# A change to a kernel

A Trainium2 kernel in raw Bass. Each change is traced through the code before it is run; then its result is given, and at the end why.

## The inputs

From the reference program:

~~~python
kernel_name = 'mk_gnn_preln_d2_gnn_r32_5d701c'
~~~

The reference program's inputs, by name, type and shape:

~~~text
x: float32 [3125, 160]
src: int32 [53125]
dst: int32 [53125]
edge_attr_16: float32 [53125, 16]
edge_attr_4: float32 [53125, 4]
node_vec1: float32 [3125, 1]
L0_gnn_gamma_s: float32 [64]
L0_gnn_beta_s: float32 [64]
L0_gnn_gamma_v: float32 [32]
L0_gnn_Ws_src: float32 [64, 64]
L0_gnn_Wv_src: float32 [32, 32]
L0_gnn_Ws_dst: float32 [64, 64]
L0_gnn_Wv_dst: float32 [32, 32]
L0_gnn_W_rbf: float32 [16, 224]
L0_gnn_W_alpha: float32 [96, 64]
L0_gnn_alpha_dot: float32 [1, 4, 16]
L0_gnn_Ws_val: float32 [96, 64]
L0_gnn_Wv_val: float32 [128, 32]
L0_gnn_Wg: float32 [64, 32]
L0_gnn_w2_ss: float32 [64]
L0_gnn_w2_sv: float32 [64]
L0_gnn_w2_vs: float32 [32]
L0_gnn_w2_vv0: float32 [32]
L0_gnn_w2_vv1: float32 [32]
L0_gnn_Ws_vlin: float32 [96, 64]
L0_gnn_Wv_vlin: float32 [128, 32]
L0_gnn_Wps: float32 [64, 64]
L0_gnn_Wpv: float32 [32, 32]
L1_gnn_wm000: float32 [64, 1, 64]
L1_gnn_wm011: float32 [64, 1, 32]
L1_gnn_wm101: float32 [32, 1, 32]
L1_gnn_wm110: float32 [32, 1, 64]
L1_gnn_lm0: float32 [64, 64]
L1_gnn_lm1: float32 [32, 32]
L1_gnn_wu000: float32 [64, 64, 64]
L1_gnn_wu011: float32 [64, 32, 32]
L1_gnn_wu101: float32 [32, 64, 32]
L1_gnn_wu110: float32 [32, 32, 64]
L1_gnn_lu0: float32 [64, 64]
L1_gnn_lu1: float32 [32, 32]
~~~

## The kernel

This version passes the check below. Parts that the changes do not touch are left out, as marked.

~~~python
from contextlib import ExitStack
import concourse.bass as bass
from concourse import mybir
F32 = mybir.dt.float32
BF16 = mybir.dt.bfloat16
I32 = mybir.dt.int32
ALU = mybir.AluOpType
ACT = mybir.ActivationFunctionType
AX = mybir.AxisListType
N, E = 3125, 53125
CS, CV = 64, 32
D = CS + 3 * CV
H = 4
# ... lines 14 to 17 left out
T = 4
# ... lines 19 to 28 left out
Q = 128
EP = 53248
GE = EP // (T * Q)
WE = T * Q
# ... lines 33 to 36 left out
Y_AT, R_AT, DST_AT, POS_AT, RANK_AT = 2, 6, 23, 24, 25
HI, LO = 49, 64
# ... lines 39 to 41 left out
O_BANK, F_BANK, L_BANK = 0, (1, 0, 1, 0), (5, 1, 0, 5, 0)
# ... lines 43 to 53 left out
        self.sem, self.per = sem, per
    def value(self, g, k=None):
        return g.number(self.per, self.per if k is None else k + 1)
class Ring:
    def __init__(self, sems, per):
        self.sems, self.per = sems, per
    def of(self, g):
        return self.sems[g.off % len(self.sems)]
    def value(self, g, k=None):
        n = len(self.sems)
        return g.i * (g.stride // n * self.per) + (g.off // n + 1) * self.per
class Group:
    def __init__(self, i, off, stride=2, end=G):
        self.i, self.off, self.stride, self.end = i, off, stride, end
        self.b = off % 2
    def back(self, n):
        return Group(self.i, self.off - n, self.stride, self.end)
    def ahead(self, n):
        return self.back(-n)
    def number(self, per, plus=0):
        return self.i * (self.stride * per) + (self.off * per + plus)
    def exists(self):
        return not (isinstance(self.i, int) and not 0 <= self.off < self.end)
def wait(eng, event, g, k=None):
    if not g.exists():
        return
    if isinstance(event, Ring):
        eng.wait_ge(event.of(g), event.value(g))
    else:
        eng.wait_ge(event.sem, event.value(g, k))
class Count:
    def __init__(self, sem, step=1):
        self.sem, self.step, self.n = sem, step, 0
    def __call__(self, ins):
        self.n += self.step
        ins.then_inc(self.sem, self.step)
        return self.n
    def wait(self, eng, n=None):
        eng.wait_ge(self.sem, self.n if n is None else n)
def build(nc, x, src, dst, edge4, edges, dst_at, w, out):
    ctx = ExitStack()
    with ctx:
# ... lines 96 to 99 left out
        def event(name, per=1):
# ... lines 101 to 109 left out
        in_order = dram("in_order", (EP, PAY))
        ranks = dram("ranks", (HI * LO,), I32)
# ... lines 112 to 114 left out
        ps = ctx.enter_context(nc.psum_tensor("ps", [128, 8, 512], F32))
        xs = sb("xs", [P, NT, D])
        hs = sb("hs", [P, NT, D])
        ident = sb("ident", [128, 128])
        before = sb("before", [128, 128])
        first_row = sb("first_row", [128, 128])
        places = sb("places", [128, 128])
        after = sb("after", [HI, HI])
# ... lines 123 to 127 left out
        cut = {"at": 0}
        def part(width, dt=F32):
            a = cut["at"]
            cut["at"] = a + width
            assert cut["at"] <= 42000, cut["at"]
            v = room[:, a:a + width]
            return v if dt == F32 else v.bitcast(dt)
# ... lines 135 to 170 left out
        local = [part(T * Q).rearrange("p (t e) -> p t e", t=T) for _ in range(2)]
# ... lines 172 to 179 left out
        b_step = part(128)[0:1]
        b_end = part(H * (TB + 1))[0:1].rearrange("p (h t) -> p h t", h=H)
        b_start = part(H * (TB + 1))[0:1].rearrange("p (h t) -> p h t", h=H)
        b_into = part(2 * H * TB)[0:1].rearrange("p (k c) -> p k c", k=2)
        b_rest = part(2 * H)[0:1].rearrange("p (k h) -> p k h", k=2)
        b_was = part(1)[0:1]
        b_carry = part(2 + H)
        b_max = part(128)
        b_rank0 = part(TB)
        b_prev0 = part(1)
        place = part(TB)
        hop = part(TB)
        rank0_i = part(TB, I32)
        edge_end = cut["at"]
        cut["at"] = w_at = max(node_end, edge_end)
        wl_all = part(5 * 128)
        wL = [wl_all[0:64, k * 128:(k + 1) * 128] for k in range(5)]
        wX0, wX4 = part(128), part(128)
        wV = [part(32) for _ in range(3)]
        wV4 = part(96)
        wG = part(96)
        wLr = part(H)
        wUg, wUs = part(UW), part(CS + CV)
        w2col = part(8)
# ... lines 204 to 211 stand in the diff
        n_rank_i = part(LO, I32)[0:HI]
        sort_at = cut["at"]
        cut["at"] = 0
        s_pay = [part(T * PAY).rearrange("p (t c) -> p t c", t=T) for _ in range(4)]
        s_hi = [part(T * HI).rearrange("p (t c) -> p t c", t=T) for _ in range(2)]
        s_lo = [part(T * LO).rearrange("p (t c) -> p t c", t=T) for _ in range(2)]
        s_hiT = [part(WE)[0:HI] for _ in range(2)]
# ... lines 219 to 225 stand in the diff
        cleared = sem("cleared")
        weights_loaded = Count(sem("weights_loaded"), 16)
        dve_step, pool_step = sem("dve_step"), sem("pool_step")
        weights_scaled = sem("weights_scaled")
        var_ready, std_ready = sem("var_ready"), sem("std_ready")
        consts_made = sem("consts_made")
        nn_ready = sem("nn_ready")
        nn_taken, nodes_turned, turned_kept = event("nn_taken"), event("nodes_turned", 2), event("turned_kept", 2)
        projected, projection_kept = event("projected"), event("projection_kept")
        tables_stored = sem("tables_stored")
        settled = [sem("pool_settled"), sem("sync_settled"), sem("tensor_settled")]
        dst_loaded = sem("dst_loaded")
        many_made, many_added = event("many_made", 2), event("many_added")
        totals_made, offsets_made, base_made = sem("totals_made"), sem("offsets_made"), sem("base_made")
        def settle(eng, k):
            eng.sem_inc(settled[k], 1)
        def fold(ap):
            return ap.rearrange("(p t) c -> p (t c)", p=P)
        src_v, dst_v = src.rearrange("(p t) -> p t", p=P), dst.rearrange("(p t) -> p t", p=P)
        y_v = fold(edge4)
        def norm(dve, dv, raw, res, c, root, relu, stat, tmp, var_ready, std_ready):
            bc = lambda k: stat[:, k, :].unsqueeze(2).broadcast_to([P, NT, c])
            dv(nc.vector.tensor_reduce(stat[:, 0, :], raw, AX.X, ALU.add))
            dv.wait(dve)
# ... lines 250 to 255 left out
            dv(nc.vector.tensor_reduce(stat[:, 2, :], tmp[:, :, 0:c], AX.X, ALU.add))
# ... lines 257 to 286 left out
        def turn(pe, j, tile, taken, turned, kept):
# ... lines 288 to 290 left out
            nc.tensor.transpose(ps[:, b, 0:P], tile[b][:, 0:128], ident[0:P, 0:P]).then_inc(turned.sem, 1)
            nc.tensor.transpose(ps[0:32, b, 128:128 + P], tile[b][:, 128:D], ident[0:P, 0:P]).then_inc(turned.sem, 1)
        def keep_turned(act, j, left, right, turned, kept, used):
# ... lines 294 to 296 left out
            nc.scalar.activation(left[b][:, 0:P], ps[:, b, 0:P], ACT.Copy).then_inc(kept.sem, 1)
            nc.scalar.activation(right[b][0:32, 0:P], ps[0:32, b, 128:128 + P], ACT.Copy).then_inc(kept.sem, 1)
# ... lines 299 to 304 left out
        with nc.Block() as block:
            @block.sync
            def _(sp):
# ... lines 308 to 365 left out
                sp.dma_start(ranks.rearrange("(p c) -> p c", p=HI), n_rank_i).then_inc(tables_stored, 16)
# ... lines 367 to 372 left out
            def _(pool):
# ... lines 374 to 376 left out
                nc.gpsimd.memset(wB, 0.0).then_inc(cleared, 1)
                nc.gpsimd.memset(ident[:, :], 0.0).then_inc(pool_step, 1)
                nc.gpsimd.memset(before[:, :], 1.0).then_inc(pool_step, 1)
                nc.gpsimd.memset(first_row[:, :], 1.0).then_inc(pool_step, 1)
                nc.gpsimd.memset(after[:, :], 1.0).then_inc(pool_step, 1)
                nc.gpsimd.memset(zero_row, 0.0).then_inc(consts_made, 1)
                nc.gpsimd.iota(pcol_i[:, :], pattern=[[0, 1]], base=N, channel_multiplier=1).then_inc(pool_step, 1)
                nc.gpsimd.iota(prow_i[:, :], pattern=[[0, 1]], base=0, channel_multiplier=1).then_inc(pool_step, 1)
                pool.wait_ge(pool_step, 7)
                nc.gpsimd.tensor_copy(places[:, :], places_i).then_inc(consts_made, 1)
                nc.gpsimd.tensor_copy(pcol[:, :], pcol_i[:, :]).then_inc(consts_made, 1)
                nc.gpsimd.tensor_copy(prow[:, :], prow_i[:, :]).then_inc(consts_made, 1)
                nc.gpsimd.affine_select(out=ident[:, :], in_=ident[:, :], compare_op=ALU.not_equal, fill=1.0,
                                        base=0, pattern=[[-1, 128]], channel_multiplier=1).then_inc(consts_made, 1)
                nc.gpsimd.affine_select(out=before[:, :], in_=before[:, :], compare_op=ALU.is_gt, fill=0.0,
                                        base=0, pattern=[[-1, 128]], channel_multiplier=1).then_inc(consts_made, 1)
                nc.gpsimd.affine_select(out=first_row[:, :], in_=first_row[:, :], compare_op=ALU.is_equal, fill=0.0,
                                        base=0, pattern=[[0, 128]], channel_multiplier=1).then_inc(consts_made, 1)
                nc.gpsimd.affine_select(out=after[:, :], in_=after[:, :], compare_op=ALU.is_gt, fill=0.0,
                                        base=0, pattern=[[1, HI]], channel_multiplier=-1).then_inc(consts_made, 1)
                pool.wait_ge(nn_ready, 4)
                take_tiles(pool, n_tile, nn, nn_taken, nodes_turned)
            @block.vector
            def _(dve):
# ... lines 401 to 406 stand in the diff
                dv.wait(dve)
                dv(nc.vector.tensor_scalar(cut_i, dst_i, 63, None, ALU.bitwise_and))
                dv.wait(dve)
                dv(nc.vector.tensor_copy(lo, cut_i))
                dv.wait(dve)
                def hots(c):
                    wait(dve, many_added, c.back(2))
                    v = many[c.b]
                    for o, at, n in ((v[:, 0:16 * HI], hi, HI), (v[:, 16 * HI:], lo, LO)):
                        nc.vector.tensor_tensor(o.rearrange("p (t c) -> p t c", t=16),
                                                at[:, bass.ds(c.number(16), 16)].unsqueeze(2).broadcast_to([Q, 16, n]),
                                                places[:, 0:n].unsqueeze(1).broadcast_to([Q, 16, n]),
                                                ALU.is_equal).then_inc(many_made.sem, 1)
# ... lines 420 to 426 stand in the diff
                for k, v in enumerate((n_hist, n_there)):
                    nc.vector.tensor_reduce(n_total[:, k:k + 1], v, AX.X, ALU.add).then_inc(totals_made, 1)
                    dv(nc.vector.tensor_tensor_scan(n_upto[:, k * LO:(k + 1) * LO], v, n_zero, 0.0, ALU.add, ALU.add))
                dve.wait_ge(offsets_made, 1)
                dv(nc.vector.tensor_copy(n_off, ps[0:HI, 5, 0:2]))
                dv.wait(dve)
                for k, v in enumerate((n_hist, n_there)):
# ... lines 434 to 439 stand in the diff
                nc.vector.tensor_scalar(n_rank, n_rank, float(NOWHERE), None, ALU.add).then_inc(base_made, 1)
                dve.wait_ge(base_made, 4)
                nc.vector.tensor_copy(n_rank_i, n_rank).then_inc(base_made, 1)
                dve.wait_ge(inputs_loaded, 64)
                norm(dve, dv, xs[:, :, :], hs[:, :, :], D, 1, True, stat, tmp, var_ready, std_ready)
                sn = stage[:, :, 0:CS]
                norm(dve, dv, hs[:, :, 0:CS], sn, CS, 2, False, stat, tmp, var_ready, std_ready)
                row = lambda a, b: gam[0:P, a:b].unsqueeze(1).broadcast_to([P, NT, b - a])
                dv(nc.vector.tensor_tensor(sn, sn, row(0, CS), ALU.mult))
                dv.wait(dve)
                nc.vector.tensor_tensor(nn[:, :, SC:SC + CS], sn, row(CS, 2 * CS), ALU.add).then_inc(nn_ready, 1)
                vec = hs[:, :, CS:D]
                dv(nc.vector.tensor_tensor(tmp[:, :, 0:3 * CV], vec, vec, ALU.mult))
                dv.wait(dve)
                dv(nc.vector.tensor_reduce(stat[:, 2, :], tmp[:, :, 0:3 * CV], AX.X, ALU.add))
                dv.wait(dve)
                nc.vector.tensor_scalar(stat[:, 3, :], stat[:, 2, :], 1.0 / CV, EPS, ALU.mult, ALU.add).then_inc(var_ready, 1)
                dve.wait_ge(std_ready, 3)
                dv(nc.vector.reciprocal(stat[:, 5, :], stat[:, 4, :]))
                dv.wait(dve)
                dv(nc.vector.tensor_tensor(tmp[:, :, 0:3 * CV], vec,
                                           stat[:, 5, :].unsqueeze(2).broadcast_to([P, NT, 3 * CV]), ALU.mult))
                dv.wait(dve)
                for o, i in to_rows(nn, tmp[:, :, 0:3 * CV]):
# ... lines 464 to 481 left out
                    for r, c, n, k, f in ((j, s_at, CS, 1, 0.5 * S3), (b, plus, CV, 2, 0.5 * S2), (a, minus, CV, 2, -0.5 * S2)):
                        mul(wUg[32 * r:32 * r + 32, at + c:at + c + n], w2col[32 * r:32 * r + 32, k:k + 1], f)
                for ins in sc:
                    ins.then_inc(weights_scaled, 1)
                dve.wait_ge(weights_scaled, len(sc))
            @block.scalar
            def _(act):
                for r in (1, 2, 3):
                    root_of(act, r)
                act.wait_ge(weights_loaded.sem, weights_loaded.n)
                def body(j, new, old):
                    g = j.back(1)
                    if new:
                        keep_turned(act, j, nA, nB, nodes_turned, turned_kept, projected)
                    if old:
                        wait(act, projected, g)
                        nc.scalar.activation(stage[:, bass.ds(g.number(1), 1), :], ps[0:P, 2 + g.b:3 + g.b, 0:2 * D],
                                             ACT.Copy).then_inc(projection_kept.sem, 1)
                node_steps(act, body)
            @block.tensor
            def _(pe):
                pe.wait_ge(consts_made, 8)
                def tally(c):
                    wait(pe, many_made, c)
# ... lines 506 to 514 stand in the diff
                pe.wait_ge(totals_made, 2)
                nc.tensor.matmul(ps[0:HI, 5, 0:2], after[:, :], n_total, start=True, stop=True).then_inc(offsets_made, 1)
                pe.wait_ge(nn_ready, 4)
                pe.wait_ge(weights_loaded.sem, weights_loaded.n)
                def body(j, new, old):
                    g = j.back(1)
                    if new:
                        turn(pe, j, n_tile, nn_taken, nodes_turned, turned_kept)
                    if old:
                        wait(pe, turned_kept, g)
                        wait(pe, projection_kept, g.back(2))
                        o = ps[0:P, 2 + g.b, 0:2 * D]
                        nc.tensor.matmul(o, nA[g.b][:, 0:P], wA, start=True, stop=True)
                        for a in (V2, D + V2):
                            ins = nc.tensor.matmul(o[:, a:a + CV], nB[g.b][0:32, 0:P], wB[0:32, a:a + CV],
                                                   start=False, stop=True, skip_group_check=True)
                        ins.then_inc(projected.sem, 1)
                node_steps(pe, body)
        def sort_steps(eng, body):
            for j in range(8):
                body(Group(0, j, 4, GE))
            with eng.Fori(0, (GE - 12) // 4) as i:
                for u in range(4):
                    body(Group(i, u + 8, 4, GE))
            for j in range(GE - 4, GE):
                body(Group(0, j, 4, GE))
        sort_ctx = ExitStack()
        sort_sems = []
        def sort_sem(name):
            sort_sems.append(sort_ctx.enter_context(nc.semaphore(name)))
            return sort_sems[-1]
        def sort_event(name, per=1):
            return Event(sort_sem(name), per)
        def sort_ring(name, n, per):
            return Ring([sort_sem(f"{name}_{k}") for k in range(n)], per)
        pays_loaded, pays_placed = sort_ring("pays_loaded", 4, 16), sort_ring("pays_placed", 4, 16 * T)
# ... lines 551 to 557 stand in the diff
        with nc.Block() as block:
            @block.sync
            def _(sp):
                rows_v = edges.rearrange("(p c) w -> p (c w)", p=Q)
                def body(g):
                    wait(sp, pays_placed, g.back(4))
                    sp.dma_start(s_pay[g.off % 4].rearrange("p t c -> p (t c)"),
                                 rows_v[:, bass.ds(g.number(T * PAY), T * PAY)]).then_inc(pays_loaded.of(g), 16)
                sort_steps(sp, body)
            @block.gpsimd
            def _(pool):
                def body(g):
                    q = g.off % 4
                    wait(pool, pos_made, g)
                    settle(pool, 0)
                    for t in range(T):
                        nc.gpsimd.indirect_dma_start(in_order, bass.IndirectOffsetOnAxis(ap=s_pos[q][:, t:t + 1], axis=0),
                                                     s_pay[q][:, t, :], None).then_inc(pays_placed.of(g), 16)
                sort_steps(pool, body)
                for j in range(GE - 4, GE):
                    wait(pool, pays_placed, Group(0, j, 4, GE))
            @block.vector
            def _(dve):
                def hots(n):
                    b = n.b
                    wait(dve, looked_up, n.back(2))
                    wait(dve, picked, n.back(2))
                    for o, at, c in ((s_hi[b], hi, HI), (s_lo[b], lo, LO)):
                        nc.vector.tensor_tensor(o, at[:, bass.ds(n.number(T), T)].unsqueeze(2).broadcast_to([Q, T, c]),
                                                places[:, 0:c].unsqueeze(1).broadcast_to([Q, T, c]),
                                                ALU.is_equal).then_inc(hots_made.sem, 1)
                def earlier(j):
                    b, q = j.b, j.off % 4
                    wait(dve, pays_loaded, j)
                    wait(dve, dst_turned, j)
                    wait(dve, early_counted, j.back(2))
                    for t in range(T):
                        nc.vector.scalar_tensor_tensor(s_early[b][:, t, :], ps[:, b, t * Q:(t + 1) * Q],
                                                       s_pay[q][:, t, DST_AT:DST_AT + 1], before[:, :],
                                                       ALU.is_equal, ALU.mult).then_inc(early_seen.sem, 1)
                def find(j):
                    b, q = j.b, j.off % 4
                    wait(dve, looked_up, j)
                    wait(dve, found, j.back(2))
                    nc.vector.tensor_tensor(s_pick[b], ps[:, 5 + b, :].rearrange("p (t k c) -> p t k c", t=T, k=2),
                                            s_lo[b].unsqueeze(2).broadcast_to([Q, T, 2, LO]), ALU.mult).then_inc(picked.sem, 1)
                    wait(dve, picked, j)
                    nc.vector.tensor_reduce(s_pay[q][:, :, POS_AT:POS_AT + 2], s_pick[b], AX.X, ALU.add).then_inc(found.sem, 1)
                    wait(dve, found, j)
                    wait(dve, early_counted, j)
                    nc.vector.tensor_tensor(s_pos[q], s_pay[q][:, :, POS_AT], s_cnt[b], ALU.add).then_inc(pos_made.sem, 1)
                def body(j):
                    if j.ahead(1).exists():
                        hots(j.ahead(1))
                    earlier(j)
                    find(j)
                hots(Group(0, 0, 4, GE))
                sort_steps(dve, body)
# ... lines 616 to 636 stand in the diff
                        nc.scalar.activation(s_early[b][:, t, :], s_early[b][:, t, :], ACT.Copy,
                                             accum_out=s_cnt[b][:, t:t + 1]).then_inc(early_counted.sem, 1)
                sort_steps(act, body)
            @block.tensor
# ... lines 641 to 648 stand in the diff
                    wait(pe, pays_loaded, j)
                    wait(pe, early_seen, j.back(2))
                    for t in range(T):
                        ins = tr(ps[:, b, t * Q:(t + 1) * Q], s_pay[q][:, t, DST_AT:DST_AT + 1].broadcast_to([Q, Q]), ident[:, :])
                    ins.then_inc(dst_turned.sem, 1)
                    wait(pe, hots_made, j)
                    wait(pe, hi_kept, j.back(2))
                    settle(pe, 2)
# ... lines 657 to 670 stand in the diff
            @block.sync
            def _(sp):
                for v in sort_sems:
                    sp.sem_clear(v)
        sort_ctx.close()
        places_cleared = sem("places_cleared")
        edges_loaded = ring("edges_loaded", 4, 16)
        nodes_gathered = pair("nodes_gathered", 2 * T * 16)
        outer_built = event("outer_built")
        feat_added, feat_dup = event("feat_added"), event("feat_dup", 2)
        outer_turned, outer_kept = event("outer_turned"), event("outer_kept")
        f_turned, f_kept = event("f_turned", 4), event("f_kept", 4)
        l_made, prod_made = event("l_made", 5), event("prod_made", 5)
        x_made, v_made, xv_kept = event("x_made"), event("v_made"), event("xv_kept", 3)
        g_made, tg_made, sg_made = event("g_made"), event("tg_made"), event("sg_made", 2)
        gv_made = event("gv_made")
        lg_made, lg_kept = event("lg_made"), event("lg_kept", 2)
        us_made, u_made, zeroed = event("us_made"), event("u_made", T), event("zeroed")
        t0_made, comb, folded = event("t0_made", 4 * T), event("comb", 4 * T), event("folded")
        vx_made, local_made = event("vx_made", 5), event("local_made")
        sm_made, rows_kept = event("sm_made", T), event("rows_kept", T)
        rows_stored = sem("rows_stored")
        spread, spread_kept = event("spread"), event("spread_kept", 3)
        scanned = event("scanned", 3)
# ... lines 695 to 709 left out
        def halves(j):
            return j.exists(), j.back(1).exists()
# ... lines 712 to 719 left out
        def batch_of(j):
            s = Group(j.i, j.off // 8 - 1, 1, NBATCH)
            return s if j.off % 8 == 0 and s.exists() else None
        def batch_in(k):
            return Group(k.i, k.off // 8, 1, NBATCH)
        with nc.Block() as block:
            @block.sync
            def _(sp):
                def load(g):
                    q = g.off % 4
# ... lines 730 to 732 left out
                    sp.dma_start(e_pay[q], in_order[bass.ds(g.number(WE), WE), :].rearrange("(t p) c -> p t c", p=Q)
                                 ).then_inc(edges_loaded.of(g), 16)
                def store(k):
# ... lines 736 to 738 left out
                    u = k.off % 8
                    at = [sp.value_load(rank0_i[0:1, T * u + t:T * u + t + 1], min_val=0, max_val=N) for t in range(T)]
                    for t in range(T):
                        wait(sp, rows_kept, k, t)
                        settle(sp, 1)
                        if t or k.back(1).exists():
                            sp.wait_ge(rows_stored, k.number(16 * T, 16 * t))
                            settle(sp, 1)
                        sp.dma_start(sums[bass.ds(at[t], Q), :], rows[(T * u + t) % 8]).then_inc(rows_stored, 16)
                for g in range(3):
                    load(Group(0, g, 8, GE))
                def body(j):
                    n, k = j.ahead(3), j.back(LAG)
                    if n.exists():
                        load(n)
                    if k.exists():
# ... lines 755 to 758 left out
            def _(pool):
# ... lines 760 to 769 left out
                def gather(g):
                    b, q = g.b, g.off % 4
# ... lines 772 to 781 left out
                def body(j):
                    n = j.ahead(2)
                    if n.exists():
# ... lines 785 to 787 left out
            def _(dve):
                def radial(g):
                    b, q = g.b, g.off % 4
                    wait(dve, edges_loaded, g)
                    wait(dve, outer_turned, g.back(2))
                    nc.vector.tensor_tensor(outer[b].rearrange("p t (c r) -> p t c r", c=4),
                                            e_pay[q][:, :, R_AT:R_AT + NB].unsqueeze(2).broadcast_to([Q, T, 4, NB]),
                                            e_pay[q][:, :, Y_AT:Y_AT + 4].unsqueeze(3).broadcast_to([Q, T, 4, NB]),
# ... lines 796 to 803 left out
                def combine(g, t, c):
# ... lines 805 to 812 left out
                    h = ht[g.off % 8]
                    nc.vector.scalar_tensor_tensor(
                        h[:, t, at:at + n], ps[:, U_BANK[t], U_AT[c]:U_AT[c] + n],
                        e_pay[g.off % 4][:, t, Y_AT + c:Y_AT + c + 1], h[:, t, at:at + n],
# ... lines 817 to 822 left out
                def weigh(k):
                    b, u = k.b, k.off % 8
# ... lines 825 to 827 left out
                    for a, n in HEADS:
                        nc.vector.tensor_tensor(
                            vx[b][:, :, a:a + H * n].rearrange("p t (h a) -> p t h a", h=H),
                            ht[u][:, :, a:a + H * n].rearrange("p t (h a) -> p t h a", h=H),
                            e.unsqueeze(3).broadcast_to([Q, T, H, n]), ALU.mult).then_inc(vx_made.sem, 1)
                    nc.vector.tensor_copy(vx[b][:, :, D:SW], e).then_inc(vx_made.sem, 1)
                    wait(dve, place_made, batch_in(k))
                    nc.vector.tensor_tensor(local[b], places[:, :].unsqueeze(1).broadcast_to([Q, T, Q]),
                                            place[:, T * u:T * u + T].unsqueeze(2).broadcast_to([Q, T, Q]),
                                            ALU.is_equal).then_inc(local_made.sem, 1)
                def scan_tiles(s):
                    wait(dve, spread_kept, s)
                    wait(dve, fin_step, s.back(1))
                    nc.vector.tensor_tensor(b_gap[:, 1:Q], b_rank[:, 0:Q - 1], b_rank[:, 1:Q], ALU.subtract).then_inc(scanned.sem, 1)
                    wait(dve, scanned, s, 0)
                    nc.vector.tensor_tensor_scan(b_fore, b_gap[:, 0:Q], b_logit, LOW, ALU.add, ALU.max).then_inc(scanned.sem, 1)
                    nc.vector.tensor_tensor_scan(b_back[:, ::-1], b_gap[:, Q:0:-1], b_logit[:, ::-1], LOW, ALU.add, ALU.max
                                                 ).then_inc(scanned.sem, 1)
                def scan_batch(s):
                    fore, back, lead, tail = (b_row[:, 128 * k:128 * k + 128] for k in range(4))
                    heads = lambda v: v.rearrange("p (h t) -> p h t", h=H)
                    step = lambda ins: ins.then_inc(row_step.sem, 1)
# ... lines 850 to 879 left out
                def maxima(s):
                    wait(dve, carry_kept, s)
                    wait(dve, ends_turned, s)
                    nc.vector.tensor_tensor_scan(b_fore, b_gap[:, 0:Q], b_logit, b_carry[:, 0:1], ALU.add, ALU.max).then_inc(fin_step.sem, 1)
                    nc.vector.tensor_tensor_scan(b_back[:, ::-1], b_gap[:, Q:0:-1], b_logit[:, ::-1], b_carry[:, 1:2],
# ... lines 885 to 895 left out
                def next_rows(s, k):
                    step = lambda ins: ins.then_inc(late_step.sem, 1)
# ... lines 898 to 906 left out
                    for a, n in HEADS + ((D, 1),):
                        step(nc.vector.tensor_tensor(row_kept[:, a:a + H * n].rearrange("p (h a) -> p h a", h=H),
                                                     rows[7][:, a:a + H * n].rearrange("p (h a) -> p h a", h=H),
                                                     b_carry[:, 2:2 + H].unsqueeze(2).broadcast_to([Q, H, n]), ALU.mult))
                    if k.exists():
                        dve.wait_ge(rows_stored, k.number(16 * T, 16 * T))
                    step(nc.vector.tensor_copy(rank0_i, b_rank0))
                def body(j):
# ... lines 915 to 918 left out
                    if k.exists():
# ... lines 920 to 923 left out
                    if old:
                        wait(dve, vx_made, g.back(8))
                        nc.vector.memset(ht[g.off % 8][:, :, V0:V0 + 2 * CV], 0.0).then_inc(zeroed.sem, 1)
# ... lines 927 to 937 left out
                    if old:
# ... lines 939 to 941 left out
                        v = ht[g.off % 8][:, :, V0:V0 + 2 * CV]
                        nc.vector.tensor_tensor(v, v, ht[g.off % 8][:, :, D:HW], ALU.add).then_inc(folded.sem, 1)
# ... lines 944 to 946 left out
                    if n.exists():
# ... lines 948 to 962 left out
            def _(act):
                def keep(out_, in_, ev, scale=1.0):
                    nc.scalar.activation(out_, in_, ACT.Copy, scale=scale).then_inc(ev.sem, 1)
# ... lines 966 to 970 left out
                def keep_row(k, t):
                    if not k.exists():
                        return
                    u = k.off % 8
                    wait(act, sm_made, k, t)
                    if k.back(2).exists():
# ... lines 977 to 981 left out
                def body(j):
# ... lines 983 to 1001 left out
                    if old:
                        wait(act, vx_made, g.back(8))
                        wait(act, us_made, g)
                        h = ht[g.off % 8]
                        for t in range(T):
                            for c, to, at, n in ((0, SC, 0, CS), (1, D, CS, CV), (2, D + CV, CS, CV), (3, V2, CS, CV)):
                                nc.scalar.activation(h[:, t, to:to + n], ps[:, 2, t * 96 + at:t * 96 + at + n], ACT.Copy,
                                                     scale=e_pay[g.off % 4][:, t, Y_AT + c:Y_AT + c + 1]).then_inc(t0_made.sem, 1)
# ... lines 1010 to 1033 left out
                    if new:
# ... lines 1035 to 1040 left out
                        u = j.off % 8
                        keep(logit[:, :, T * u:T * u + T], ps[:, 2, 0:T * H].rearrange("p (t h) -> p h t", t=T), lg_kept)
                        keep(ranks_of[:, :, T * u:T * u + T],
                             e_pay[j.off % 4][:, :, RANK_AT].unsqueeze(1).broadcast_to([Q, H, T]), lg_kept)
                        wait(act, sg_made, j, 0)
                        nc.scalar.activation(sg[64:128, :], sg[64:128, :], ACT.Copy, bias=1.0).then_inc(sg_made.sem, 1)
# ... lines 1047 to 1053 left out
                    if j.ahead(1).exists():
# ... lines 1055 to 1058 left out
            def _(pe):
                tr = nc.tensor.transpose
                mm = nc.tensor.matmul
                def weights_of(j, k):
                    if k == 0:
                        wait(pe, gv_made, j.back(1))
                    elif k < 3:
# ... lines 1066 to 1068 left out
                    mm(ps[:, L_BANK[k], :], wL[k], oT, start=True, stop=True).then_inc(l_made.sem, 1)
                def scalars_terms(g):
                    wait(pe, sg_made, g)
                    wait(pe, lg_kept, g, 0)
                    for t in range(T):
                        ins = mm(ps[:, 2, t * 96:(t + 1) * 96], sg[:, t * Q:(t + 1) * Q], wUs, start=True, stop=True)
                    ins.then_inc(us_made.sem, 1)
                def vectors_terms(g, t):
# ... lines 1077 to 1081 left out
                    mm(ps[:, U_BANK[t], 0:UW], gv[:, t * Q:(t + 1) * Q], wUg[0:96, :], start=True, stop=True).then_inc(u_made.sem, 1)
                def sum_rows(k, t):
                    if not k.exists():
                        return
                    n = T * (k.off % 8) + t
# ... lines 1087 to 1093 left out
                    mm(ps[:, 7, 0:SW], local[k.b][:, t, :], vx[k.b][:, t, :], start=True, stop=True)
                    mm(ps[0:1, 7, 0:SW], hop[:, n:n + 1], rows[(n - 1) % 8] if n else row_kept, start=False, stop=True,
                       skip_group_check=True).then_inc(sm_made.sem, 1)
                def body(j):
                    new, old = halves(j)
                    g, k, s = j.back(1), j.back(LAG), batch_of(j)
                    if new:
# ... lines 1101 to 1103 left out
                        for t in range(T):
                            ins = tr(ps[0:64, O_BANK, t * Q:(t + 1) * Q], outer[j.b][:, t, :], ident[:, :])
                        ins.then_inc(outer_turned.sem, 1)
                    if s:
                        wait(pe, tg_made, g)
                        wait(pe, lg_kept, g)
                        tr(ps[:, 6, 0:128], logit_all, ident[:, :])
                        tr(ps[:, 6, 128:256], rank_all, ident[:, :])
                        mm(ps[:, 6, 256:256 + TB], first_row[:, :], rank, start=True, stop=True).then_inc(spread.sem, 1)
                    if new:
                        wait(pe, feat_added, j)
                        for p, a in enumerate((0, 32, 64, 128)):
# ... lines 1116 to 1121 left out
                            elif p > 1:
# ... lines 1123 to 1125 left out
                            for t in range(T):
                                ins = tr(ps[:, F_BANK[p], t * Q:(t + 1) * Q], feat[:, t, a:a + 128], ident[:, :])
                            ins.then_inc(f_turned.sem, 1)
# ... lines 1129 to 1144 left out
                    if s:
                        wait(pe, spread_kept, s)
                        wait(pe, scanned, s)
                        for p, col in enumerate((b_fore[:, Q - 1:Q], b_back[:, 0:1], b_rank[:, 0:1], b_rank[:, Q - 1:Q])):
                            ins = tr(ps[0:1, 6, 128 * p:128 * p + 128], col, ident[:, :])
                        ins.then_inc(ends_turned.sem, 1)
# ... lines 1151 to 1154 left out
                    if new:
                        wait(pe, t0_made, g)
                        wait(pe, prod_made, j)
                        mm(ps[:, 2, :], wX0, prod[0], start=True, stop=False)
                        mm(ps[:, 2, :], wX4, prod[4], start=False, stop=True).then_inc(x_made.sem, 1)
                        mm(ps[0:96, 5, :], wV4, prod[4], start=True, stop=True)
                        for p in range(3):
                            ins = mm(ps[32 * p:32 * p + 32, 5, :], wV[p], prod[1 + p], start=False, stop=True,
                                     skip_group_check=True)
                        ins.then_inc(v_made.sem, 1)
                    if s:
# ... lines 1166 to 1168 left out
                        for p in range(2):
                            mm(ps[:, 6, p:p + 1], b_into[:, p], first_row[0:1, 0:1], start=True, stop=True)
                        mm(ps[:, 6, 2:2 + H], first_row[0:1, :], b_rest[:, 1], start=True, stop=True).then_inc(carried.sem, 1)
                    if new:
# ... lines 1173 to 1176 left out
                        mm(ps[0:96, 6, :], wG[64:128, :], xv[64:128, :], start=True, stop=True).then_inc(g_made.sem, 1)
                        wait(pe, xv_kept, j)
                        for t in range(T):
                            ins = mm(ps[:, 2, t * H:(t + 1) * H], rl[:, t * Q:(t + 1) * Q], wLr, start=True, stop=True)
                        ins.then_inc(lg_made.sem, 1)
                    sum_rows(k, 3)
                    if s:
                        wait(pe, ex_ready, s)
                        wait(pe, rows_kept, k)
                        tr(ps[:, 7, 0:128], b_max, ident[:, :]).then_inc(ex_turned.sem, 1)
# ... lines 1187 to 1215 left out
        with nc.Block() as block:
# ... lines 1217 to 1304 left out
            def _(act):
# ... lines 1306 to 1312 left out
                def keep_projections(j, new, old):
# ... lines 1314 to 1316 left out
                    if old:
                        wait(act, proj_made, g)
                        wait(act, proj_stored, g.back(2))
                        nc.scalar.activation(stage3[:, g.b, 0:320], ps[0:P, 4 + 2 * g.b, 0:320], ACT.Copy).then_inc(proj_kept.sem, 1)
                        nc.scalar.activation(stage3[:, g.b, 320:PW], ps[0:P, 5 + 2 * g.b, 0:PW - 320], ACT.Copy
# ... lines 1322 to 1324 left out
            def _(pe):
                pe.wait_ge(agg_ready, 1)
                pe.wait_ge(weights3_loaded.sem, weights3_loaded.n)
                def output(j, new, old):
# ... lines 1329 to 1331 left out
                    if old:
# ... lines 1333 to 1336 left out
                        nc.tensor.matmul(o[:, D - CV:D], aB[g.b][0:32, 0:P], wPv[0:32, D - CV:D], start=False, stop=True,
                                         skip_group_check=True).then_inc(out_made.sem, 1)
# ... lines 1339 to 1342 left out
                def projections(j, new, old):
# ... lines 1344 to 1346 left out
                    if old:
                        wait(pe, h1_kept, g)
                        wait(pe, proj_kept, g.back(2))
                        for k, (a, e, thirds) in enumerate(((0, 320, ((P_ONE + D - CV, CV), (P_DIST + D - CV, CV))),
# ... lines 1351 to 1353 left out
                            for c, n in thirds:
                                last = nc.tensor.matmul(o[:, c - a:c - a + n], aB[g.b][0:32, 0:P], wMB[0:32, c:c + n],
                                                        start=False, stop=True, skip_group_check=True)
# ... lines 1357 to 1379 left out
        with nc.Block() as block:
            @block.sync
            def _(sp):
                def load(g):
# ... lines 1384 to 1390 left out
                    last = isinstance(g.i, int) and g.off == G - 1
# ... lines 1392 to 1440 left out
            def _(dve):
# ... lines 1442 to 1447 left out
                def masks(j):
# ... lines 1449 to 1462 left out
                    nc.vector.tensor_reduce(m_cnt, m_early, AX.X, ALU.add).then_inc(m_counted.sem, 1)
# ... lines 1464 to 1503 left out
            def _(pe):
                def body(j):
                    new, old = halves(j)
                    if new:
                        wait(pe, m_copied, j)
                        wait(pe, m_masked, j.back(2))
                        for t in range(T):
                            ins = nc.tensor.transpose(ps[0:P, j.b, t * P:(t + 1) * P],
                                                      m_src_f[j.b][:, t:t + 1].broadcast_to([P, P]), ident[0:P, 0:P])
                        ins.then_inc(m_turned.sem, 1)
                    if old:
# ... lines 1515 to 1518 left out
                        for t in range(T):
                            if t % 2 == 0:
                                wait(pe, m_kept, g.back(2), t // 2)
                            ins = nc.tensor.matmul(ps[0:P, 2 + 2 * b + t // 2, (t % 2) * D:(t % 2 + 1) * D],
                                                   m_same[b][:, t, :], m_edge[b][:, t, :], start=True, stop=True)
                            if t % 2:
                                ins.then_inc(m_summed.sem, 1)
                steps(pe, body)
            @block.scalar
            def _(act):
                def body(j):
# ... lines 1530 to 1534 left out
                    for k in range(2):
                        wait(act, m_summed, g, k)
                        nc.scalar.activation(m_msg[g.b][:, 2 * k:2 * k + 2, :],
                                             ps[0:P, 2 + 2 * g.b + k, 0:2 * D].rearrange("p (t c) -> p t c", t=2),
                                             ACT.Copy).then_inc(m_kept.sem, 1)
# ... lines 1540 to 1584 left out
        with nc.Block() as block:
# ... lines 1586 to 1623 left out
            def _(dve):
# ... lines 1625 to 1656 left out
                def total(j, k):
                    wait(dve, z_halved, j, k)
                    nc.vector.tensor_reduce(slots[:, bass.ds(j.number(1), 1), k, :],
                                            zbuf[k % 2][:, 0:YW // 2].rearrange("p (s w) -> p w s", w=CV).unsqueeze(1),
                                            AX.X, ALU.add).then_inc(z_summed.sem, 1)
                def body(j):
                    q000(j, 0)
                    if j.back(1).exists():
# ... lines 1665 to 1693 left out
            def _(act):
                nc.scalar.activation(x0a0[:, :, 0:CS], hs[:, :, 0:CS], ACT.Copy).then_inc(x_copied, 1)
                v = hs[:, :, CS:D].rearrange("p j (c k) -> p k j c", k=3)
                for k in range(3):
                    nc.scalar.activation(x1[:, :, k * CV:(k + 1) * CV], v[:, k], ACT.Copy).then_inc(x_copied, 1)
                for r in (0, 64):
                    nc.scalar.activation(both[r:r + CS, :], ident[r:r + CS, r:r + CS], ACT.Copy).then_inc(both_made, 1)
# ... lines 1701 to 1704 left out
                def keep(out_, in_, ev):
                    nc.scalar.activation(out_, in_, ACT.Copy).then_inc(ev.sem, 1)
# ... lines 1707 to 1731 left out
            def _(pe):
# ... lines 1733 to 1735 left out
                def turn_quad(j, k):
# ... lines 1737 to 1744 left out
                    for c in range(4):
                        at = 128 * (4 * k + c)
                        ins = nc.tensor.transpose(ps[:, 4 + k % 2, c * P:(c + 1) * P], q[:, at:at + 128], ident[0:P, 0:P])
                    ins.then_inc(q_turned.sem, 1)
                def add_quad(j, k):
# ... lines 1750 to 1752 left out
                    for c in range(4):
                        n, r = 4 * k + c, CS * (c % 2)
                        ins = nc.tensor.matmul(ps[r:r + CS, 6, 0:P], wQ[:, n * CS:(n + 1) * CS], qT[k % 3][:, c * P:(c + 1) * P],
                                               start=(n < 2), stop=True, skip_group_check=True)
                    ins.then_inc(q_used.sem, 1)
                def body(j):
                    wait(pe, tile_kept, j.back(1))
                    wait(pe, tile_taken, j)
                    nc.tensor.transpose(ps[:, 7, 0:P], cat_tile, ident[0:P, 0:P]).then_inc(cat_turned.sem, 1)
                    nc.tensor.transpose(ps[0:96, 7, 128:128 + P], x1_tile, ident[0:P, 0:P]).then_inc(cat_turned.sem, 1)
                    wait(pe, cat_kept, j)
                    wait(pe, z_made, j.back(1))
                    for k in range(YW // 512):
                        ins = nc.tensor.matmul(ps[0:P, k, :], catT, wY[:, 512 * k:512 * (k + 1)], start=True, stop=True)
                    ins.then_inc(y_made.sem, 1)
# ... lines 1768 to 1776 left out
                    nc.tensor.matmul(o[:, 0:CS], sumT, both, start=False, stop=True, skip_group_check=True).then_inc(tile_made.sem, 1)
# ... lines 1778 to 1784 left out
def kernel(**inputs):
# ... lines 1786 to 1807 left out
    args += [laid_out("edges", edges), laid_out("dst_at", at.reshape(Q, GE * T))]
# ... lines 1809 to 1813 left out
~~~

## The check

Each version is built for the chip and then run in the instruction-level simulator with its race detector on. The run must end, and the outputs must be finite and agree with the reference within bounds. A version can fail by a data race, a semaphore race, a deadlock, NaN or inf, wrong values, a read of memory that it has not written, or a refusal by the build. The simulator fills memory that was never written with NaN and refuses most reads of bytes that still belong to an earlier tile.

## Change 1, to the kernel above

~~~diff
--- before.py
+++ after.py
@@ -204,8 +204,11 @@
         l0_end = cut["at"]
         hi, lo = part(GE * T), part(GE * T)
         dst_i, cut_i = part(GE * T, I32), part(GE * T, I32)
+        nothing = part((HI + 1) // 2, BF16)[:, 0:HI]
         many = [part(16 * (HI + LO) // 2, BF16) for _ in range(2)]
         n_hist, n_there, n_upto, n_zero = part(LO)[0:HI], part(LO)[0:HI], part(2 * LO)[0:HI], part(LO)[0:HI]
+        n_each = part(T * LO)[0:HI].rearrange("p (t c) -> p t c", t=T)
+        n_start = part(T * LO)[0:HI].rearrange("p (t c) -> p t c", t=T)
         n_total, n_base = part(2)[0:HI], part(2 * LO)[0:HI]
         n_off = part(2)[0:HI]
         n_rank = part(LO)[0:HI]
@@ -219,7 +222,7 @@
         s_early = [part(WE).rearrange("p (t e) -> p t e", t=T) for _ in range(2)]
         s_cnt = [part(T) for _ in range(2)]
         s_pick = [part(T * 2 * LO).rearrange("p (t k c) -> p t k c", t=T, k=2) for _ in range(2)]
-        s_snap = [part(2 * LO)[0:HI] for _ in range(8)]
+        s_snap = [part(T * 2 * LO)[0:HI].rearrange("p (t c) -> p t c", t=T) for _ in range(2)]
         s_pos = [part(T, I32) for _ in range(4)]
         assert cut["at"] <= w_at
         inputs_loaded = sem("inputs_loaded")
@@ -401,6 +404,7 @@
                 dv = Count(dve_step)
                 dve.wait_ge(dst_loaded, 16)
                 dve.wait_ge(consts_made, 8)
+                dv(nc.vector.memset(nothing, 0.0))
                 dv(nc.vector.tensor_scalar(cut_i, dst_i, 6, None, ALU.arith_shift_right))
                 dv.wait(dve)
                 dv(nc.vector.tensor_copy(hi, cut_i))
@@ -420,7 +424,9 @@
                 chunks(dve, hots)
                 dve.wait_ge(many_added.sem, GE * T // 16)
                 dv(nc.vector.memset(n_zero, 0.0))
-                dv(nc.vector.tensor_copy(n_hist, ps[0:HI, 4, 0:LO]))
+                dv(nc.vector.tensor_copy(n_each, ps[0:HI, 4, 0:T * LO].rearrange("p (t c) -> p t c", t=T)))
+                dv.wait(dve)
+                dv(nc.vector.tensor_reduce(n_hist, n_each.rearrange("p t c -> p c t"), AX.X, ALU.add))
                 dv.wait(dve)
                 dv(nc.vector.tensor_scalar(n_there, n_hist, 0.5, None, ALU.is_gt))
                 dv.wait(dve)
@@ -434,6 +440,11 @@
                     nc.vector.scalar_tensor_tensor(n_base[:, k * LO:(k + 1) * LO], n_upto[:, k * LO:(k + 1) * LO],
                                                    n_off[:, k:k + 1], v, ALU.add, ALU.subtract).then_inc(base_made, 1)
                 dve.wait_ge(base_made, 2)
+                dv(nc.vector.tensor_copy(n_start[:, 0, :], n_base[:, 0:LO]))
+                for t in range(1, T):
+                    dv.wait(dve)
+                    dv(nc.vector.tensor_tensor(n_start[:, t, :], n_start[:, t - 1, :], n_each[:, t - 1, :], ALU.add))
+                dv.wait(dve)
                 nc.vector.scalar_tensor_tensor(n_rank, n_base[:, LO:2 * LO], -float(NOWHERE), n_there,
                                                ALU.add, ALU.mult).then_inc(base_made, 1)
                 dve.wait_ge(base_made, 3)
@@ -506,9 +517,10 @@
                     v = many[c.b]
                     oh = v[:, 0:16 * HI].rearrange("p (t c) -> p t c", t=16)
                     ol = v[:, 16 * HI:].rearrange("p (t c) -> p t c", t=16)
+                    if isinstance(c.i, int) and c.off == 0:
+                        nc.tensor.matmul(ps[0:HI, 4, 0:T * LO], nothing, v[:, 0:T * LO], start=True, stop=True)
                     for t in range(16):
-                        begin = isinstance(c.i, int) and c.off == 0 and t == 0
-                        ins = nc.tensor.matmul(ps[0:HI, 4, 0:LO], oh[:, t, :], ol[:, t, :], start=begin, stop=True,
+                        ins = nc.tensor.matmul(ps[0:HI, 4, LO * (t % T):LO * (t % T + 1)], oh[:, t, :], ol[:, t, :], start=False, stop=True,
                                                skip_group_check=True)
                     ins.then_inc(many_added.sem, 1)
                 chunks(pe, tally)
@@ -551,7 +563,7 @@
         counts_set = sort_sem("counts_set")
         hots_made = sort_event("hots_made", 2)
         dst_turned, hi_turned, hi_kept = sort_event("dst_turned"), sort_event("hi_turned"), sort_event("hi_kept")
-        counted, snapped = sort_event("counted", T), sort_event("snapped", T)
+        counted, snapped = sort_event("counted"), sort_event("snapped")
         looked_up = sort_event("looked_up", T)
         early_seen, early_counted = sort_event("early_seen", T), sort_event("early_counted", T)
         picked, found, pos_made = sort_event("picked"), sort_event("found"), sort_event("pos_made")
@@ -616,21 +628,18 @@
             @block.scalar
             def _(act):
                 for k in range(8):
-                    nc.scalar.activation(s_snap[k][:, LO:2 * LO], n_base[:, LO:2 * LO], ACT.Copy).then_inc(counts_set, 1)
+                    nc.scalar.activation(s_snap[k // T][:, k % T, LO:2 * LO], n_base[:, LO:2 * LO], ACT.Copy).then_inc(counts_set, 1)
                 def body(j):
                     b = j.b
                     wait(act, hi_turned, j)
                     wait(act, looked_up, j.back(2))
                     nc.scalar.activation(s_hiT[b], ps[0:HI, 2 + b, :], ACT.Copy).then_inc(hi_kept.sem, 1)
-                    for t in range(T):
-                        if t:
-                            wait(act, counted, j, t - 1)
-                        elif j.back(1).exists():
-                            wait(act, counted, j.back(1))
-                        else:
-                            act.wait_ge(counts_set, 9)
-                        wait(act, looked_up, j.back(2), t)
-                        nc.scalar.activation(s_snap[T * b + t][:, 0:LO], ps[0:HI, 4, 0:LO], ACT.Copy).then_inc(snapped.sem, 1)
+                    if j.back(1).exists():
+                        wait(act, counted, j.back(1))
+                    else:
+                        act.wait_ge(counts_set, 9)
+                    nc.scalar.activation(s_snap[b][:, :, 0:LO], ps[0:HI, 4, 0:T * LO].rearrange("p (t c) -> p t c", t=T),
+                                         ACT.Copy).then_inc(snapped.sem, 1)
                     wait(act, pos_made, j.back(2))
                     for t in range(T):
                         wait(act, early_seen, j, t)
@@ -641,8 +650,8 @@
             def _(pe):
                 tr = nc.tensor.transpose
                 mm = nc.tensor.matmul
-                tally = ps[0:HI, 4, 0:LO]
-                mm(tally, ident[0:HI, 0:HI], n_base[:, 0:LO], start=True, stop=True).then_inc(counts_set, 1)
+                tally = ps[0:HI, 4, 0:T * LO]
+                mm(tally, ident[0:HI, 0:HI], n_start.rearrange("p t c -> p (t c)"), start=True, stop=True).then_inc(counts_set, 1)
                 pe.wait_ge(counts_set, 9)
                 def body(j):
                     b, q = j.b, j.off % 4
@@ -657,14 +666,15 @@
                     for t in range(T):
                         ins = tr(ps[0:HI, 2 + b, t * Q:(t + 1) * Q], s_hi[b][:, t, :], ident[:, :])
                     ins.then_inc(hi_turned.sem, 1)
+                    wait(pe, snapped, j)
                     for t in range(T):
-                        wait(pe, snapped, j, t)
-                        mm(tally, s_hi[b][:, t, :], s_lo[b][:, t, :], start=False, stop=True,
-                           skip_group_check=True).then_inc(counted.sem, 1)
-                        if t == 0:
-                            wait(pe, hi_kept, j)
-                            wait(pe, picked, j.back(2))
-                        mm(ps[:, 5 + b, 2 * LO * t:2 * LO * (t + 1)], s_hiT[b][:, t * Q:(t + 1) * Q], s_snap[T * b + t],
+                        ins = mm(tally[:, LO * t:LO * (t + 1)], s_hi[b][:, t, :], s_lo[b][:, t, :], start=False, stop=True,
+                                 skip_group_check=True)
+                    ins.then_inc(counted.sem, 1)
+                    wait(pe, hi_kept, j)
+                    wait(pe, picked, j.back(2))
+                    for t in range(T):
+                        mm(ps[:, 5 + b, 2 * LO * t:2 * LO * (t + 1)], s_hiT[b][:, t * Q:(t + 1) * Q], s_snap[b][:, t, :],
                            start=True, stop=True).then_inc(looked_up.sem, 1)
                 sort_steps(pe, body)
         with nc.Block() as block:
~~~

### Trace

1. The hunks, in order.
   - Scratch: `nothing` (bf16, 49 columns), `n_each` and `n_start` ([49, 4, 64] fp32) are added above `l0_end`.
   - `s_snap` changes from 8 × [49, 128] to 2 × [49, 4, 128].
   - DVE zeroes `nothing` before the one-hots.
   - DVE copies 256 columns of PSUM bank 4 to `n_each` and reduces them into `n_hist`.
   - DVE builds `n_start` by a running sum over t.
   - PE tally: a zero matmul opens 256 columns, then 16 matmuls go to slot `t % T`, all `start=False`.
   - `counted` and `snapped` go from T per group to 1.
   - ACT: one snapshot per group, and `s_snap[k // T][:, k % T, LO:2*LO]` is preset.
   - PE sort: the seed is 256 wide. Per group it waits `snapped`, does four counts, waits `hi_kept` and `picked`, then does four lookups.

2. Space. `s_snap` took 8·128 = 1024 columns and now takes 2·512 = 1024, so `assert cut["at"] <= w_at` sees the same figure. The upper region grows by 25 + 256 + 256 = 537 columns (2148 bytes) against the 42000 limit. The total cannot be formed, because most `part` calls are left out.

3. `nothing`: `part(25, BF16)` bitcasts 25 words to 50 bf16, cut to 49, on all 128 partitions. As the stationary operand [128, 49] it fits output `ps[0:HI, 4, 0:256]`. The moving `v[:, 0:256]` lies inside the 784-column high one-hots.
   Is it written before PE reads it? The memset makes dve_step 1 and the shift makes it 2. `dv.wait(dve)` asks for 2, so the memset has completed before any `hots`. PE waits `many_made`, value 2 for chunk 0, which DVE raises later. This is ordered. The moving data is 0 or 1, so the product is a true zero, never NaN.

4. Accumulation bits in tally. The zero matmul has `start=True` and covers columns 0..255 on partitions 0..48. By the Trainium skill's PSUM page it clears the bank's bits over the quadrants it touches (0 and 1) and sets those of its columns. Every later write has M = 49 and columns inside 0..255, so it adds. Without that matmul the first write to each slot would depend on stale bits; it is present and executes once, for int `c.i` with `c.off == 0`. Matmuls complete in program order on PE, so the last `ins` with `many_added` covers all 17.

5. Slot agreement. Chunk c, step t takes column 16c + t; 16 is a multiple of 4, so its slot is column mod 4. In the sort, group g and tile t take column 4g + t, slot t. Column 37 has c = 2, t = 5, slot 1; in the sort it is g = 9, t = 1. The last column, 415, has c = 25, t = 15, slot 3; in the sort it is g = 103, t = 3. They agree, and 26 chunks match `GE * T // 16` = 26.

6. DVE after tally. It waits `many_added` 26, then copies [49, 4, 64] from PSUM to SBUF, one PSUM input. `dv.wait` separates the copy from the reduce, and another separates the reduce from `n_there`. The reduce reads [49, 64, 4] and writes [49, 64], giving the same total as before. The `n_zero` memset is covered by the same waits. PE's next writes in this block go to bank 5 and to node banks 0 to 3, so bank 4 has no clash in the lines printed.

7. `n_start`. `base_made` 2 means both halves of `n_base` are written. Slot 0 is a copy; for t = 1, 2, 3 `dv.wait` precedes each add, and one more follows the last. So slot t = base + each[0..t-1]. The increments on `base_made` keep their numbers 3, 4, 5. PE reads `n_start` in the next Block, where `n_base` was already handed over. The explicit `dv.wait` means the data is finished before DVE leaves. `n_start` shares the region of `n_base`, above the sort buffers (which end by `w_at`).

8. Are positions still a permutation? For one dst value, slot t owns [start_t, start_t + each_t), disjoint and filling the old range. Within a slot, the snapshot holds earlier groups' counts of that slot, and `s_early` counts earlier rows in the same 128-edge tile. No cross-tile term is needed inside a group. The order of edges with one dst differs from before, but the array stays sorted by dst and padding, having the largest value, stays last. Only summation order changes. The rank half of the lookup still comes from `n_base[:, LO:2*LO]`.

9. Seed. `ident[0:49, 0:49]` against `n_start` as [49, 256] writes the whole tally with `start=True`, setting all 256 columns' bits. It raises `counts_set` by 1 and ACT's eight presets add 8; both sides wait for 9. The presets k = 0..7 cover [0..1][0..3].

10. First trips. j = 0: ACT keeps hiT, waits `counts_set` 9, snapshots, `snapped` = 1. PE waits 1, counts four slots, `counted` = 1, waits `hi_kept` 1, looks up, `looked_up` = 4. j = 1: ACT waits `counted` 1 and fills `s_snap[1]`. j = 2: ACT waits `looked_up` for group 0 (value 4) before hiT and hence before overwriting `s_snap[0]`. The removed per-tile `looked_up` wait is therefore covered by this earlier full one.
   Middle, i = 10, off = 9 (group 49): `snapped` target is 10·4 + 10 = 50, and `counted` for back(1) is 49. Last, j = 103: 104 and 103. All match one increment per group.

11. Bank 4 conflict between ACT's read and PE's write? Counts of j wait `snapped` j; snapshot j waits `counted` j-1, whose increment sits on the fourth matmul. Both directions are ordered. The lookups write banks 5 and 6, read by DVE `find`, guarded by `picked` j-2 and `looked_up` j as before.

12. Removed waits: `counted` t-1 within a group protected a single shared tally; the slots are now snapshotted together. DVE reuse of `s_hi` and `s_lo` waits `looked_up` n-2, and the counts precede the lookups on PE, so both reads are done.

13. Cycle check. `snapped` j needs `hi_turned` j (raised by PE earlier in the same body), `looked_up` j-2 and `counted` j-1, all behind PE's point. ACT then waits `pos_made` j-2 and `early_seen` j; DVE's `earlier(j)` needs `dst_turned` j, which PE raised first, and `early_counted` j-2. `find(j)` needs `looked_up` j, which PE gives without ACT's early counts. No cycle closes.

14. Weighing. No printed line yields a fault. The riskiest access is ACT's single snapshot of bank 4 over `s_snap[b]`; `wait(act, counted, j.back(1))` and `wait(act, looked_up, j.back(2))` close it, with `wait(pe, snapped, j)` on the other side. The residual risk is the unseen scratch total. The forecast is that the version will pass.

Verdict before the run: it passes the check (chance of passing: 91 in 100).

### Result

The version passed the check.

## Why change 1 passed

A near version failed with a data race:

~~~text
RaceCondition: Single-core race (core 0)
WRITE(in_order) without proper synchronization with prior op WRITE(in_order) that updates pays_placed_0 to 32, but this WRITE only waited on pays_placed_0 >= 0. Both are SDMA packets (numbered per (queue, engine) ring, over the whole run, in the order their producers registered them): prior is packet #1 on SWDGE queue 0 (qPoolDynamic) engine 12; current is packet #4 on SWDGE queue 0 (qPoolDynamic) engine 12: same ring (engine 12), but no packet from #1 up to (not including) #4 carries DMB or WB, and a bit on the later packet itself orders nothing before it. Remedy: DMB or WB on the earlier pac [cut]
[cut]
~~~

From that version to this one:

~~~diff
--- before.py
+++ after.py
@@ -205,4 +205,5 @@
         hi, lo = part(GE * T), part(GE * T)
         dst_i, cut_i = part(GE * T, I32), part(GE * T, I32)
+        nothing = part((HI + 1) // 2, BF16)[:, 0:HI]
         many = [part(16 * (HI + LO) // 2, BF16) for _ in range(2)]
         n_hist, n_there, n_upto, n_zero = part(LO)[0:HI], part(LO)[0:HI], part(2 * LO)[0:HI], part(LO)[0:HI]
@@ -404,4 +405,5 @@
                 dve.wait_ge(dst_loaded, 16)
                 dve.wait_ge(consts_made, 8)
+                dv(nc.vector.memset(nothing, 0.0))
                 dv(nc.vector.tensor_scalar(cut_i, dst_i, 6, None, ALU.arith_shift_right))
                 dv.wait(dve)
@@ -516,7 +518,8 @@
                     oh = v[:, 0:16 * HI].rearrange("p (t c) -> p t c", t=16)
                     ol = v[:, 16 * HI:].rearrange("p (t c) -> p t c", t=16)
+                    if isinstance(c.i, int) and c.off == 0:
+                        nc.tensor.matmul(ps[0:HI, 4, 0:T * LO], nothing, v[:, 0:T * LO], start=True, stop=True)
                     for t in range(16):
-                        begin = isinstance(c.i, int) and c.off == 0 and t < T
-                        ins = nc.tensor.matmul(ps[0:HI, 4, LO * (t % T):LO * (t % T + 1)], oh[:, t, :], ol[:, t, :], start=begin, stop=True,
+                        ins = nc.tensor.matmul(ps[0:HI, 4, LO * (t % T):LO * (t % T + 1)], oh[:, t, :], ol[:, t, :], start=False, stop=True,
                                                skip_group_check=True)
                     ins.then_inc(many_added.sem, 1)
~~~

The tightest place is the first pass over PSUM bank 4, where four 64-column tallies share one bank. The rule is the Trainium skill's PSUM page: a `start=True` matmul clears the written-bits of the whole 2 KiB bank on the quadrants it touches, and a later non-start matmul overwrites wherever the bit is clear. Here one matmul with `nothing` as stationary operand opens all `T * LO` = 256 columns with zeros. All 16 tally matmuls then use `start=False` and add.

The near version used `start=begin` with `t < T`, giving four starts. Each start cleared the bits of the slots before it, so t = 4, 5 and 6 overwrote slots 0, 1 and 2, and the counts of edge columns 0, 1 and 2 (384 edges) were lost. Only slot 3 kept its first count. `n_each` came out too small, so `n_hist` and `n_start` placed the ranges too close together and they overlapped. The scatter through `s_pos` then likely sent two edges to one row of `in_order`, the unordered `WRITE(in_order)` pair that the message reports. The message names the late symptom, and the lines that differ hold only the tally's opening. The `memset` of `nothing` completes before any one-hot, because `dv.wait(dve)` waits for count 2.

On a chip. No chip run of this version is shown, and a pass in the simulator leaves that open.

The trace in hindsight. The forecast was right. Step 4 decided it: one opening start sets the bits of columns 0..255, and every later write adds. Its counterfactual is stale bits; the near version shows the other danger, a start per slot. Step 3 closes the order of `nothing`, and step 8 the disjoint ranges whose loss gives the near race. Recounted: 537 columns, 26 chunks, column 415 in slot 3, `snapped` targets 50 and 104 all hold. Step 8's claim that padding has the largest value rests on left-out lines, and step 6's bank list partly so. Step 14 ranks the ACT snapshot as riskiest, although the bank opening was. The pass settles the scratch total that step 2 could not form.

To carry over. When one PSUM accumulator is split into column slots of the same bank, check that no slot's start comes while another of them is still accumulating. A lost count can surface later as colliding scatter addresses rather than as wrong values.
